# A change to a kernel

A Trainium2 kernel in raw Bass. Each change is traced through the code before it is run; then its result is given, and at the end why.

## The inputs

From the reference program:

~~~python
kernel_name = 'mk_prb_d1_jaxref_r4_9699ae'
_drawn_inputs = setup_inputs
def setup_inputs(seed: int=0):
    np.random.seed(seed)
    _w = jnp.asarray
    def _L0_attn_setup():
        import jax, jax.numpy as jnp
        import numpy as np
        N_HEADS = 16
        D_MODEL = 256
        SEQ_LEN = 512
        BATCH = 4
        key = jax.random.key(seed)
        k1, k2, k3 = jax.random.split(key, 3)
        std = 1.0 / np.sqrt(D_MODEL)
        x = jax.random.normal(k1, (BATCH, SEQ_LEN, D_MODEL), dtype=jnp.float32)
        w_qkv = std * jax.random.normal(k2, (D_MODEL, 3 * D_MODEL), dtype=jnp.float32)
        w_o = std * jax.random.normal(k3, (D_MODEL, D_MODEL), dtype=jnp.float32)
        return {'x': x, 'w_qkv': w_qkv, 'w_o': w_o}
    _L0_attn_in = _L0_attn_setup()
    def _L0_ffn_setup():
        import jax, jax.numpy as jnp
        import numpy as np
        EPS = 1e-09
        key = jax.random.key(seed)
        k1, k2, k3, k4 = jax.random.split(key, 4)
        B, T, H, D, E = (2, 512, 256, 256, 8)
        x = jax.random.normal(k1, (B, T, H), dtype=jnp.float32)
        gate_w = jax.random.normal(k2, (E, H), dtype=jnp.float32) * 0.02
        gate_up_proj = jax.random.normal(k3, (E, H, 2 * D), dtype=jnp.float32) * 0.02
        down_proj = jax.random.normal(k4, (E, D, H), dtype=jnp.float32) * 0.02
        return {'x': x, 'gate_w': gate_w, 'gate_up_proj': gate_up_proj, 'down_proj': down_proj}
    _L0_ffn_in = _L0_ffn_setup()
    _d = {'L0_attn_x': _L0_attn_in['x'], 'L0_attn_w_qkv': _L0_attn_in['w_qkv'], 'L0_attn_w_o': _L0_attn_in['w_o'], 'L0_ffn_gate_w': _L0_ffn_in['gate_w'], 'L0_ffn_gate_up_proj': _L0_ffn_in['gate_up_proj'], 'L0_ffn_down_proj': _L0_ffn_in['down_proj']}
    _x0 = _d['L0_attn_x']
    _d['L0_attn_x'] = jax.random.normal(jax.random.fold_in(jax.random.key(seed), 1), (4, 2048, 256), dtype=_x0.dtype)
    del _x0
    return _d
def setup_inputs(seed=0):
    import zlib
    import numpy as np
    out = dict(_drawn_inputs(seed))
    spreads = {}
    factors = {'L0_ffn_gate_w': 5.39, 'L0_ffn_gate_up_proj': 4.695, 'L0_ffn_down_proj': 4.7}
    for name, (base, spread) in spreads.items():
        noise = np.random.default_rng([zlib.crc32(name.encode()), seed]).standard_normal(out[name].shape)
        drawn = base * np.exp(spread * noise) if base else spread * noise
        out[name] = jnp.asarray(drawn.astype(out[name].dtype))
    for name, factor in factors.items():
        out[name] = (out[name] * factor).astype(out[name].dtype)
    return out
~~~

## The kernel

This version passes the check below. Parts that the changes do not touch are left out, as marked.

~~~python
import concourse.bass as bass
from concourse import mybir
from contextlib import ExitStack
F32 = mybir.dt.float32
BF16 = mybir.dt.bfloat16
I32 = mybir.dt.int32
U32 = mybir.dt.uint32
ALU = mybir.AluOpType
ACT = mybir.ActivationFunctionType
AX = mybir.AxisListType
def wait_alone(eng, sem, value, passed):
    eng.wait_ge(sem, value)
    eng.sem_inc(passed, 1)
BATCH, T, D = 4, 2048, 256
HEADS, HD = 16, 16
TOK = BATCH * T
P = 128
# ... lines 18 to 21 left out
NEG = -1e30
SCALE = 1.0 / 16.0
BLK = 512
JT = BLK // P
NBLK = TOK // BLK
SLOT_TILES = -(-(2 * TOK + EXPERTS * (P - 1)) // P)
SLOT_TILES += -SLOT_TILES % 8
GH = 4
HGS = HEADS // GH
GROUPS = BATCH * HGS
CH = 512
NCH = T // CH
QT = CH // P
VW = 32
Q_TERMS = [0, 0, 1, 1, 0, 2]
K_TERMS = [0, 1, 0, 1, 2, 0]
QK_ROWS = HD * len(Q_TERMS)
SHIFT_ROWS = 3
B_ROWS = QK_ROWS + SHIFT_ROWS
STEPS = [(c, kt) for c in range(NCH) for kt in range(QT * (c + 1))]
NSTEP = len(STEPS)
LAG = 2
RING = 4
def max_units():
    out = []
    for c in range(NCH):
        for r in range(QT):
            qt = QT * c + r
            for slot in range(c):
                out += [(c, slot, qt, [h], slot * CH, CH, False) for h in range(GH)]
            w = (r + 1) * P
            per = {1: 4, 2: 2, 3: 1, 4: 1}[r + 1]
            out += [(c, c, qt, list(range(h, h + per)), c * CH, w, True) for h in range(0, GH, per)]
    return out
UNITS = max_units()
NUNIT = len(UNITS)
def timetable(lead=78, shift_after=2):
    at = [[] for _ in range(NSTEP)]
    ends, done = [], 0
    for c, kt in STEPS:
        done += CH - P * max(0, kt - QT * c)
        ends.append(done)
    total = ends[-1]
    def put(t, kind, n):
        at[t % NSTEP].append((kind, -(t // NSTEP), n))
    work, last = 0, {}
    for n, (c, slot, qt, heads, k0, w, diag) in enumerate(UNITS):
        work += len(heads) * w // GH
        t = next(x for x in range(-NSTEP, NSTEP)
                 if ends[x % NSTEP] + total * (x // NSTEP) + lead * P >= work)
        put(t, "unit", n)
        last[c] = t
    for c in range(NCH):
        put(last[c], "fold", c)
        put(last[c] + shift_after, "shift", c)
        put(max(s for s, (x, _) in enumerate(STEPS) if x == c) + LAG, "evac", c)
    for row in at:
        row.sort(key=lambda x: (["unit", "fold", "evac", "shift"].index(x[0]), x[1], x[2]))
    return at
TABLE = timetable()
# ... lines 82 to 86 left out
def layernorm_qkv(nc, x, w_qkv, gate_w, xn_d, split_d, v_d, logits, ident):
    x_t = x.rearrange("b (n j p) d -> (b n) p j d", j=JT, p=P)
    xn_t = xn_d.rearrange("(n j p) d -> n p j d", j=JT, p=P)
    with ExitStack() as ctx:
        def sb(name, shape, dt=F32):
            return ctx.enter_context(nc.sbuf_tensor(name, shape, dt))
        def sem(name):
            return ctx.enter_context(nc.semaphore(name))
# ... lines 95 to 111 left out
        v_sb = [sb(f"v_sb{u}", [P, HGS, JT, GH * VW]) for u in range(2)]
        pT = ctx.enter_context(nc.psum_tensor("pT", [P, KC, BLK], F32))
        pQK = [ctx.enter_context(nc.psum_tensor(f"pQK{o}", [P, BLK], F32)) for o in range(4)]
        pV = [ctx.enter_context(nc.psum_tensor(f"pV{o}", [P, BLK], F32)) for o in range(2)]
# ... lines 116 to 142 left out
        block = ctx.enter_context(nc.Block())
        def every_block(eng, step):
            step(0, 0, 0)
            step(1, 1, 0)
            with eng.Fori(0, NBLK // 2 - 2) as i:
# ... lines 148 to 156 left out
        def _(sp):
# ... lines 158 to 161 left out
            def step(n, u, k):
                sp.wait_ge(xn_done, n + 1)
                sp.dma_start(xn_t[bass.ds(n, 1)].squeeze(0), xn_sb[u][:, :, :]).then_inc(spilled[u], 16)
                if not (isinstance(n, int) and n >= NBLK - 2):
                    sp.dma_start(x_sb[u][:, :, :], x_t[bass.ds(n + 2, 1)].squeeze(0)).then_inc(x_loaded[u], 16)
                for o in range(4):
                    side, half = o // 2, o % 2
                    sp.wait_ge(lo_done, 4 * n + o + 1)
                    sp.dma_start(split_d[:, side, half * P:half * P + P, bass.ds(n * BLK, BLK)]
                                 .rearrange("t r c -> r t c"), parts[u][:, o, :, :]).then_inc(spilled[u], 16)
                sp.wait_ge(v_copied, 4 * n + 4)
                sp.dma_start(v_d[:, :, bass.ds(n * JT, JT), :].rearrange("g p j w -> p g j w"),
# ... lines 174 to 178 left out
        def _(pool):
            nc.gpsimd.memset(ident[:, :], 0.0).then_inc(ident_zero, 1)
            pool.wait_ge(ident_zero, 1)
            nc.gpsimd.affine_select(out=ident[:, :], in_=ident[:, :], compare_op=ALU.not_equal, fill=1.0,
                                    base=0, pattern=[[-1, P]], channel_multiplier=1).then_inc(ident_ready, 1)
            pool.wait_ge(w_loaded, 32)
            for c in range(KC):
                cols = w_raw[:, c, :].rearrange("p (h t d) -> p t h d", t=3, d=HD)
                for t in range(2):
                    nc.gpsimd.tensor_copy(w_qk[:, c, t, :].rearrange("p (h d) -> p h d", d=HD), cols[:, t])
                nc.gpsimd.tensor_copy(w_vg[:, c, 0:D].rearrange("p (h d) -> p h d", d=HD),
                                      cols[:, 2]).then_inc(w_ready, 1)
# ... lines 191 to 193 left out
            for u in range(2):
                nc.gpsimd.memset(v_sb[u][:, :, :, :].rearrange("p g j (h w) -> p (g j h) w", w=VW)
                                 [:, :, HD:HD + 1], 1.0).then_inc(v_pad, 1)
# ... lines 197 to 247 left out
        def _(act):
# ... lines 249 to 260 left out
            def step(n, u, k):
# ... lines 262 to 272 left out
                for j in range(JT):
                    act.wait_ge(v_done, 4 * n + j + 1)
                    nc.scalar.activation(
                        v_sb[u][:, :, j, :].rearrange("p g (h w) -> p g h w", w=VW)[:, :, :, 0:HD],
                        pV[j % 2][:, 0:D].rearrange("p (g h d) -> p g h d", g=HGS, d=HD), ACT.Copy)
                    nc.scalar.activation(logits[:, bass.ds(n * JT + j, 1), :].squeeze(1),
# ... lines 279 to 281 left out
        def _(pe):
            pe.wait_ge(ident_ready, 1)
            pe.wait_ge(w_loaded, 32)
            for c in range(KC):
                last = nc.tensor.transpose(pV[0][:, c * EXPERTS:(c + 1) * EXPERTS], g_raw[:, c * P:(c + 1) * P],
                                           ident[0:EXPERTS, 0:EXPERTS])
            last.then_inc(gateT_done, 1)
            def transposes(n, u):
# ... lines 290 to 292 left out
                for c in range(KC):
                    for j in range(JT):
                        last = nc.tensor.transpose(pT[:, c, j * P:(j + 1) * P], xn_sb[u][:, j, c * P:(c + 1) * P],
                                                   ident[:, :])
# ... lines 297 to 300 left out
            def step(n, u, k):
                pe.wait_ge(xT_copied, n + 1)
                for o in range(4):
                    side, half = o // 2, o % 2
                    if not is_block(n, 0):
                        pe.wait_ge(rest_done, 4 * n + o - 3)
                    for c in range(KC):
                        last = nc.tensor.matmul(pQK[o][:, :], w_qk[:, c, side, half * P:half * P + P],
                                                xT[u][:, c, :], start=c == 0, stop=c == KC - 1)
                    last.then_inc(qk_done, 1)
                if not is_block(n, NBLK - 1):
                    transposes(n + 1, 1 - u)
                for j in range(JT):
                    if not (is_block(n, 0) and j < 2):
                        pe.wait_ge(v_copied, 4 * n + j - 1)
                    for c in range(KC):
                        last = nc.tensor.matmul(pV[j % 2][:, 0:D + EXPERTS], xT[u][:, c, j * P:(j + 1) * P],
# ... lines 318 to 324 stand in the diff
        def ps(name, shape, dt=F32):
# ... lines 326 to 337 stand in the diff
        shift_r2 = sb("shift_r2", [P, GH * QT])
        shift_p = sb("shift_p", [P, GH, SHIFT_ROWS, QT], BF16)
        shiftT = sb("shiftT", [SHIFT_ROWS * GH * QT, P], BF16)
        oT_sb = [sb(f"oT_sb{u}", [P, CH]) for u in range(2)]
        SENDS = 2 * TOK // P // GROUPS
        slot_now = [sb(f"slot_now{q}", [P, 1], I32) for q in range(SENDS)]
        token_now = [sb(f"token_now{q}", [P, 2], I32) for q in range(SENDS)]
# ... lines 345 to 356 stand in the diff
        pv_done = sem("pv_done")
        ring_written = sem("ring_written")
        ring_read = sem("ring_read")
        shift_max = sem("shift_max")
        shift_step = sem("shift_step")
        shift_loaded = [sem(f"shift_loaded{c}") for c in range(NCH)]
        o_copied = sem("o_copied")
        o_stored = [sem(f"o_stored{u}") for u in range(2)]
# ... lines 365 to 371 stand in the diff
        def every_period(eng, period):
            period(0, 0, 0, "first")
            with eng.Fori(0, GROUPS // 2 - 1) as i:
                period(2 * i + 1, 1, i, "inner")
                period(2 * i + 2, 0, i + 1, "inner")
            period(GROUPS - 1, 1, GROUPS // 2 - 1, "last")
        def items(s, where):
            for kind, rel, n in TABLE[s]:
                if where == "last" and rel > 0 or where == "first" and rel < 0:
                    continue
                yield kind, rel, n
        def before_first():
            return [(kind, n) for row in TABLE for kind, rel, n in row if rel == 1]
        def after_last():
# ... lines 386 to 394 left out
            return RING_PERIOD * g + x, x % PM_RING
        def shift_before(g, rel, c, where):
            rel, c = (rel, c - 1) if c else (rel - 1, NCH - 1)
            if isinstance(g, int) and g + rel < 0:
                return None
            stands = next(r for row in TABLE for kind, r, n in row if (kind, n) == ("shift", c))
            if rel == stands:
                return in_ring(g, "shift", stands, c, where)[0] + 1
            assert rel == stands - 1
            if isinstance(g, int) and g == 0:
                return in_ring(0, "shift", stands, c, "before")[0] + 1
            return in_ring(g - 1, "shift", stands, c, "inner")[0] + 1
        @block.sync
        def _(sp):
# ... lines 409 to 427 stand in the diff
                    sp.dma_start(q_op[v][QK_ROWS:B_ROWS, h, c * CH:(c + 1) * CH].rearrange("r (q p) -> r q p", p=P),
                                 shiftT[h * SHIFT_ROWS * QT:(h + 1) * SHIFT_ROWS * QT, :]).then_inc(shift_loaded[c], 16)
            def store(g, c):
                sp.wait_ge(o_copied, NCH * g + c + 1)
                for h in range(GH):
                    sp.dma_start(o_d[bass.ds(g % HGS * GH + h, 1), :, bass.ds(g // HGS * T + c * CH, CH)].squeeze(0),
# ... lines 434 to 441 stand in the diff
                for c in range(KC):
                    sp.dma_start(to[:, c, :].rearrange("p (e n) -> p e n", e=EXPERTS),
                                 w[:, c * P:(c + 1) * P, :].rearrange("e p n -> p e n")).then_inc(w_preloaded, 16)
            for kind, n in before_first():
                if kind == "shift":
                    send_shift(0, 0, n, in_ring(0, kind, 1, n, "before")[0])
            def period(g, u, k, where):
                for s in range(NSTEP):
                    if s == 0 and where != "last":
                        load_qk(g + 1, 1 - u, None if where == "first" else 2 * NSTEP * g)
                    if s == LAG + 1 and where != "last":
                        load_v(g + 1, 1 - u, None if where == "first" else NSTEP * g)
                    for kind, rel, n in items(s, where):
                        if kind == "shift":
                            send_shift(g + rel, (u + rel) % 2, n, in_ring(g, kind, rel, n, where)[0])
                        if kind == "evac":
                            store(g + rel, n)
            every_period(sp, period)
            for kind, n in after_last():
                if kind == "evac":
                    store(GROUPS - 1, n)
            for u in range(2):
                sp.wait_ge(o_stored[u], STORES * GROUPS * NCH // 2)
# ... lines 465 to 477 stand in the diff
                at = 5 * (NCH * g + c)
                if transposed is not None:
                    pool.wait_ge(ring_written, transposed)
                wait_alone(pool, shift_max, NCH * g + c + 1, passed)
                nc.gpsimd.tensor_copy(shift_p[:, :, 0, :], byhead(shift)).then_inc(shift_step, 1)
                pool.wait_ge(shift_step, at + 1)
                nc.gpsimd.tensor_tensor(byhead(shift_r), byhead(shift), shift_p[:, :, 0, :], ALU.subtract).then_inc(shift_step, 1)
                wait_alone(pool, shift_step, at + 2, passed)
                nc.gpsimd.tensor_copy(shift_p[:, :, 1, :], byhead(shift_r)).then_inc(shift_step, 1)
                pool.wait_ge(shift_step, at + 3)
                nc.gpsimd.tensor_tensor(byhead(shift_r2), byhead(shift_r), shift_p[:, :, 1, :], ALU.subtract).then_inc(shift_step, 1)
                wait_alone(pool, shift_step, at + 4, passed)
                nc.gpsimd.tensor_copy(shift_p[:, :, 2, :], byhead(shift_r2)).then_inc(shift_step, 1)
            def place(g, q, where):
# ... lines 492 to 494 left out
                nc.gpsimd.tensor_copy(slot_now[q][:, :], slots[:, bass.ds(tile, 1), rank])
                nc.gpsimd.tensor_copy(token_now[q][:, :], tokens[:, bass.ds(tile, 1), rank, :].squeeze(1)).then_inc(slot_picked, 1)
                wait_alone(pool, slot_picked, SENDS * g + q + 1, passed)
                nc.gpsimd.indirect_dma_start(slot_d, bass.IndirectOffsetOnAxis(slot_now[q][:, 0:1].bitcast(U32), 0),
# ... lines 499 to 503 left out
            def period(g, u, k, where):
                for s, (c, kt) in enumerate(STEPS):
                    if kt >= QT * c:
# ... lines 507 to 509 left out
                        nc.gpsimd.affine_select(out=tri, in_=tri, compare_op=ALU.is_ge, fill=0.0, base=0,
                                                pattern=[[0, GH], [1, P]], channel_multiplier=-1).then_inc(masked, 1)
# ... lines 512 to 520 left out
        def _(dve):
# ... lines 522 to 527 left out
            def fold(g, c, number):
# ... lines 529 to 531 left out
                nc.vector.tensor_reduce(shift[:, :].rearrange("p (h q) -> p h q", h=GH),
                                        part_max[c % 2][:, :, :, 0:c + 1], AX.X, ALU.max,
                                        negate=True).then_inc(shift_max, 1)
            def shift_copy(g, c, number, bank):
                dve.wait_ge(ring_written, number + 1)
                if not (isinstance(g, int) and g == 0 and c == 0):
                    before = (g, c - 1) if c else (g - 1, NCH - 1)
                    dve.wait_ge(shift_loaded[before[1]], SHIFTS * (before[0] + 1))
                nc.vector.tensor_copy(shiftT[:, :], pM[bank][0:SHIFT_ROWS * GH * QT, 0:P // 2].bitcast(BF16)
                                      ).then_inc(ring_read, 1)
            def do(g, kind, rel, n, where):
                if kind == "unit":
                    unit(n, *in_ring(g, kind, rel, n, where))
                if kind == "shift":
                    shift_copy(g + rel, n, *in_ring(g, kind, rel, n, where))
# ... lines 547 to 554 stand in the diff
                for s in range(NSTEP):
                    for kind, rel, n in items(s, where):
                        do(g, kind, rel, n, where)
            every_period(dve, period)
        @block.scalar
        def _(act):
            def evac(g, c):
                e = NCH * g + c
                act.wait_ge(pv_done, NSTEP * g + max(s for s, (x, _) in enumerate(STEPS) if x == c) + 1)
                if isinstance(g, int) and g == 0:
                    if c >= 2:
                        act.wait_ge(o_stored[c % 2], STORES * (c // 2))
                else:
                    act.wait_ge(o_stored[c % 2], STORES * (2 * g + c // 2))
                nc.scalar.activation(oT_sb[c % 2][:, :], pO[:, :], ACT.Copy).then_inc(o_copied, 1)
            def period(g, u, k, where):
                for s, (c, kt) in enumerate(STEPS):
                    w0 = P * max(0, kt - QT * c)
                    if not (where == "first" and s < RING):
                        act.wait_ge(pv_done, NSTEP * g + s - RING + 1)
                    for pair in range(2):
                        act.wait_ge(scores_done, 2 * (NSTEP * g + s) + pair + 1)
                        nc.scalar.activation(prob[s % RING][:, 2 * pair:2 * pair + 2, w0:CH],
                                             pS[pair][:, :, w0:CH], ACT.Exp, scale=SCALE).then_inc(exp_done, 1)
                    for kind, rel, n in items(s, where):
                        if kind == "evac":
                            evac(g + rel, n)
            every_period(act, period)
            for kind, n in after_last():
                if kind == "evac":
# ... lines 585 to 591 stand in the diff
            def unit(v, kv, n, number, bank):
                c, slot, qt, heads, k0, w, diag = UNITS[n]
                if n == 0:
                    pe.wait_ge(op_loaded[v], OPS * (kv + 1))
                ring_free(number)
                for x, h in enumerate(heads):
                    last = nc.tensor.matmul(pM[bank][:, x * w:(x + 1) * w], q_op[v][0:QK_ROWS, h, qt * P:(qt + 1) * P],
                                            k_op[v][0:QK_ROWS, h, k0:k0 + w], start=True, stop=not diag)
                    if diag:
                        last = nc.tensor.matmul(pM[bank][:, (x + 1) * w - P:(x + 1) * w], ident_b[:, :], mask_b[:, :],
                                                start=False, stop=True)
                last.then_inc(ring_written, 1)
            def shift_transpose(g, c, number, bank):
                ring_free(number)
                wait_alone(pe, shift_step, 5 * (NCH * g + c) + 5, pe_passed)
                nc.tensor.transpose(pM[bank][0:SHIFT_ROWS * GH * QT, 0:P // 2].bitcast(BF16),
                                    shift_p[:, :, :, :].rearrange("p h r q -> p (h r q)"),
                                    ident_b[:, :]).then_inc(ring_written, 1)
# ... lines 610 to 615 stand in the diff
                    pe.wait_ge(exp_done, 2 * (NSTEP * g + s) + pair - 1)
                for x in range(2):
                    h = 2 * pair + x
                    last = nc.tensor.matmul(pS[pair][:, x, w0:CH], k_op[u][:, h, kt * P:(kt + 1) * P],
                                            q_op[u][:, h, c * CH + w0:(c + 1) * CH], start=True, stop=True)
                last.then_inc(scores_done, 1)
            def values(g, u, k, s):
                c, kt = STEPS[s]
                w0 = P * max(0, kt - QT * c)
                if s == 0:
                    pe.wait_ge(v_loaded[u], 16 * (k + 1))
                if kt >= QT * c:
                    pe.wait_ge(masked, NCH * QT * g + kt + 1)
                else:
# ... lines 630 to 632 left out
                for h in range(GH):
                    last = nc.tensor.matmul(pO[h * VW:(h + 1) * VW, w0:CH], v_op[u][:, kt, h, :],
                                            prob[s % RING][:, h, w0:CH], start=kt == 0, stop=kt == QT * (c + 1) - 1,
                                            tile_position=(0, h * VW))
# ... lines 637 to 642 left out
                for s in range(NSTEP):
                    todo = [(rel, n) for kind, rel, n in items(s, where) if kind == "unit"]
                    for slot in range(4):
                        for rel, n in todo[len(todo) * slot // 4:len(todo) * (slot + 1) // 4]:
                            unit((u + rel) % 2, k + (u if rel else 0), n, *in_ring(g, "unit", rel, n, where))
                        if slot < 2:
                            scores(g, u, s, slot, where)
                        elif slot == 2 and s >= LAG:
                            values(g, u, k, s - LAG)
                        elif slot == 2 and where != "first":
                            values(g - 1, 1 - u, k - (1 - u), NSTEP + s - LAG)
                    for kind, rel, n in items(s, where):
                        if kind == "shift":
                            shift_transpose(g + rel, n, *in_ring(g, kind, rel, n, where))
# ... lines 657 to 663 stand in the diff
            return ctx.enter_context(nc.sbuf_tensor(name, shape, dt))
        def sem(name):
            return ctx.enter_context(nc.semaphore(name))
        full = [P, NT, EXPERTS]
        e_int = sb("e_int", full, I32)
        e_less = sb("e_less", full)
        z = sb("z", full)
        ez = sb("ez", full)
        prb = sb("prb", full)
        eq = sb("eq", full)
        cand = sb("cand", full)
        hot = [sb(f"hot{r}", full) for r in range(2)]
        best = [sb(f"best{r}", [P, NT]) for r in range(2)]
        first = sb("first", [P, NT])
# ... lines 678 to 684 left out
        tiles_i = sb("tiles_i", [P, EXPERTS], I32)
        tiles_i2 = sb("tiles_i2", [P, EXPERTS], I32)
        tiles_f = sb("tiles_f", [P, EXPERTS])
        ends = sb("ends", [P, EXPERTS])
        begins = sb("begins", [P, EXPERTS])
        pos = sb("pos", full)
        slot_f = sb("slot_f", [P, NT])
        lower = sb("lower", [P, P])
        ones = sb("ones", [P, P])
        pad = sb("pad", [P, SLOT_TILES, 2], I32)
        j_int = sb("j_int", [1, SLOT_TILES, EXPERTS], I32)
        j_f = sb("j_f", [1, SLOT_TILES, EXPERTS])
        j_ge = sb("j_ge", [1, SLOT_TILES, EXPERTS])
        j_e = sb("j_e", [1, SLOT_TILES])
# ... lines 699 to 704 stand in the diff
        ez_done = sem("ez_done")
        sel_done = sem("sel_done")
        counted = sem("counted")
        pad_sent = sem("pad_sent")
        block = ctx.enter_context(nc.Block())
        def over_experts(x):
            return x[:, :].unsqueeze(2).to_broadcast(full)
        @block.gpsimd
        def _(pool):
            nc.gpsimd.iota(e_int[:, :, :], [[0, NT], [1, EXPERTS]], base=-EXPERTS, channel_multiplier=0).then_inc(made, 1)
            nc.gpsimd.iota(j_int[:, :, :], [[1, SLOT_TILES], [0, EXPERTS]], base=0, channel_multiplier=0).then_inc(made, 1)
            nc.gpsimd.memset(ones[:, :], 1.0).then_inc(made, 1)
            nc.gpsimd.memset(lower[:, :], 1.0).then_inc(made, 1)
            nc.gpsimd.memset(zero[:, :], 0.0).then_inc(made, 1)
            nc.gpsimd.iota(tokens[:, :, :, 0], [[P, NT], [0, 2]], base=0, channel_multiplier=1).then_inc(made, 1)
            nc.gpsimd.iota(tokens[:, :, :, 1], [[P, NT], [TOK, 2]], base=0, channel_multiplier=1).then_inc(made, 1)
            nc.gpsimd.iota(pad[:, :, :], [[0, SLOT_TILES], [2 * TOK, 2]], base=0, channel_multiplier=0).then_inc(made, 1)
# ... lines 722 to 729 stand in the diff
            sp.wait_ge(pad_sent, 16)
        @block.scalar
        def _(act):
            act.wait_ge(z_done, 1)
            nc.scalar.activation(ez[:, :, :], z[:, :, :], ACT.Exp).then_inc(ez_done, 1)
        @block.tensor
        def _(pe):
            pe.wait_ge(filled, 1)
            pe.wait_ge(made, 8)
            pe.wait_ge(sel_done, 1)
            for out, lhsT in ((pBefore, lower), (pTile, ones)):
                nc.tensor.matmul(out[:, :, :].rearrange("p t e -> p (t e)"), lhsT[:, :],
                                 sel[:, :, :].rearrange("p t e -> p (t e)"), start=True, stop=True).then_inc(counted, 1)
        @block.vector
        def _(dve):
# ... lines 745 to 752 left out
            link(V.tensor_reduce(mx[:, :], logits[:, :, :], AX.X, ALU.max))
            V.tensor_tensor(z[:, :, :], logits[:, :, :], over_experts(mx), ALU.subtract).then_inc(z_done, 1)
# ... lines 755 to 775 left out
            for r in range(2):
                link(V.tensor_tensor(weights[:, r, :], tk[r][:, :], inv[:, :], ALU.mult))
# ... lines 778 to 789 left out
            for r in range(2):
                link(V.tensor_tensor(cand[:, :, :], pos[:, :, :], hot[r][:, :, :], ALU.mult))
                link(V.tensor_reduce(slot_f[:, :], cand[:, :, :], AX.X, ALU.add))
                link(V.tensor_copy(slots[:, :, r], slot_f[:, :]))
            link(V.tensor_copy(j_f[:, :, :], j_int[:, :, :]))
            link(V.tensor_tensor(j_ge[:, :, :], j_f[:, :, :],
                                 ends[0:1, :].unsqueeze(1).to_broadcast([1, SLOT_TILES, EXPERTS]), ALU.is_ge))
            link(V.tensor_reduce(j_e[:, :], j_ge[:, :, :], AX.X, ALU.add))
            link(V.tensor_scalar(j_e[:, :], j_e[:, :], float(EXPERTS - 1), None, ALU.min))
            link(V.tensor_copy(tile_expert[:, :], j_e[:, :]))
def experts(nc, xn_d, slot_d, tile_expert, w_gu, w_dn, y_d, ident, x, o_d, sums_d, inv_d, w_o_sb, acc):
# ... lines 801 to 805 left out
    with ExitStack() as ctx:
        def sb(name, shape, dt=F32):
            return ctx.enter_context(nc.sbuf_tensor(name, shape, dt))
        def sem(name):
            return ctx.enter_context(nc.semaphore(name))
# ... lines 811 to 823 left out
        pP = [ctx.enter_context(nc.psum_tensor(f"pP{u}", [P, D], F32)) for u in range(2)]
        pXT = ctx.enter_context(nc.psum_tensor("pXT", [P, KC, P], F32))
        pHT = ctx.enter_context(nc.psum_tensor("pHT", [P, KC, P], F32))
        pGU = [ctx.enter_context(nc.psum_tensor(f"pGU{u}", [P, 2 * FF], F32)) for u in range(2)]
        pY = [ctx.enter_context(nc.psum_tensor(f"pY{u}", [P, 512], F32)) for u in range(2)]
# ... lines 829 to 851 left out
        block = ctx.enter_context(nc.Block())
        def every_tile(eng, step):
            for n in range(GI):
                step(n, n, 0)
            with eng.Fori(0, SLOT_TILES // GI - 2) as i:
# ... lines 857 to 866 left out
        def _(sp):
            def load(ring, loaded, n, r):
                sp.dma_start(ring[r][:, :], slot_d[bass.ds(n * P, P), :]).then_inc(loaded[r], 16)
            sp.dma_start(sums[:, :], sums_d.rearrange("h (a t) -> (h a) t", a=P // HEADS)).then_inc(sums_loaded, 16)
# ... lines 871 to 876 left out
            def load_block(m):
                sp.dma_start(acc[:, bass.ds(m * JT, JT), :], x_t[bass.ds(m, 1)].squeeze(0)).then_inc(block_loaded, 16)
                cols = bass.ds(m * BLK, BLK)
                for c in range(KC):
                    heads = slice(c * HC, (c + 1) * HC)
                    sp.dma_start(o_in[:, c, :], o_d[heads, :, cols]).then_inc(block_loaded, 16)
                    sp.dma_start(inv_in[:, c, :], inv_d[heads, cols].unsqueeze(1).to_broadcast([HC, HD, BLK])
# ... lines 884 to 898 left out
        def _(pool):
            def gather(n, r, k):
# ... lines 901 to 903 left out
                nc.gpsimd.indirect_dma_start(xg[r][:, :], None, xn_d,
                                             bass.IndirectOffsetOnAxis(src[r][:, 0:1].bitcast(U32), 0),
# ... lines 906 to 908 left out
            def scatter(n, r, k):
                pool.wait_ge(y_copied, n + 1)
                wait_alone(pool, dst_loaded[r], 16 * (k + 1), passed)
                nc.gpsimd.indirect_dma_start(y_d, bass.IndirectOffsetOnAxis(dst[r][:, 1:2].bitcast(U32), 0),
# ... lines 913 to 950 left out
        def _(dve):
# ... lines 952 to 954 left out
            def divide(q, k):
# ... lines 956 to 959 left out
                cols = slice(q * P, (q + 1) * P)
                nc.vector.tensor_tensor(oT[q % 2][:, :, :], o_in[:, :, cols], inv_in[:, :, cols], ALU.mult).then_inc(oT_done, 1)
            def add(q, k):
                t = JT * (k - 1) + q
                dve.wait_ge(proj_done, FREE + t + 1)
                part = acc[:, bass.ds(t, 1), :].squeeze(1)
                nc.vector.tensor_tensor(part, pP[q % 2][:, :], part, ALU.add).then_inc(proj_added, 1)
# ... lines 967 to 985 left out
        def _(pe):
            pe.sem_inc(proj_done, FREE)
            def transpose_x(n, r, k):
# ... lines 989 to 991 left out
                for c in range(KC):
                    last = nc.tensor.transpose(pXT[:, c, :], xg[r][:, c * P:(c + 1) * P], ident[:, :])
                last.then_inc(xT_done, 1)
            def gate_up_half(n, u, e, c):
# ... lines 996 to 999 left out
                last = nc.tensor.matmul(pGU[u][:, :], xgT[u][:, c, :], w_gu[:, c, bass.ds(e * (2 * FF), 2 * FF)],
# ... lines 1001 to 1003 left out
            def transpose_h(n, u):
# ... lines 1005 to 1007 left out
                for c in range(KC):
                    last = nc.tensor.transpose(pHT[:, c, :], hid[u][:, c * P:(c + 1) * P], ident[:, :])
                last.then_inc(hidT_done, 1)
            def down_product(n, u, e):
# ... lines 1012 to 1014 left out
                for c in range(KC):
                    last = nc.tensor.matmul(pY[u][:, 0:D], hidT[u][:, c, :], w_dn[:, c, bass.ds(e * D, D)],
                                            start=c == 0, stop=c == KC - 1)
                last.then_inc(y_done, 1)
            def expert_of(n):
                return nc.tensor.value_load(tile_expert[0:1, bass.ds(n, 1)], min_val=0, max_val=EXPERTS - 1)
# ... lines 1021 to 1045 left out
def combine(nc, y_d, weights, acc, out):
# ... lines 1047 to 1049 left out
    with ExitStack() as ctx:
        def sem(name):
            return ctx.enter_context(nc.semaphore(name))
        ys = [[ctx.enter_context(nc.sbuf_tensor(f"ys{q}_{r}", [P, JT, D], F32)) for r in range(2)] for q in range(RB)]
# ... lines 1054 to 1057 left out
        block = ctx.enter_context(nc.Block())
        def every_block(eng, step):
            for n in range(RB):
                step(n, n, 0)
            with eng.Fori(0, NBLK // RB - 1) as i:
# ... lines 1063 to 1065 left out
        def _(sp):
            def step(n, q, k):
                if not isinstance(n, int):
                    sp.wait_ge(added, n - RB + 1)
                for r in range(2):
                    sp.dma_start(ys[q][r][:, :, :], y_t[r, bass.ds(n, 1)].squeeze(0)).then_inc(y_loaded[q], 16)
            every_block(sp, step)
        @block.vector
        def _(dve):
            def step(n, q, k):
                dve.wait_ge(y_loaded[q], 32 * (k + 1))
                for r in range(2):
                    for j in range(JT):
                        tile = acc[:, bass.ds(n * JT + j, 1), :].squeeze(1)
                        last = nc.vector.scalar_tensor_tensor(tile, ys[q][r][:, j, :],
                                                              weights[:, r, bass.ds(n * JT + j, 1)], tile,
# ... lines 1082 to 1088 left out
        def _(act):
            def step(n, q, k):
                act.wait_ge(added, n + 1)
                act.dma_start(out_t[bass.ds(n, 1)].squeeze(0), acc[:, bass.ds(n * JT, JT), :]).then_inc(stored, 16)
            every_block(act, step)
            act.wait_ge(stored, 16 * NBLK)
def program(nc, x, w_qkv, w_o, gate_w, gate_up, down, out):
    xn_d = nc.dram_tensor("xn_d", (TOK, D), F32, kind="Internal").ap()
    split_d = nc.dram_tensor("split_d", (3, 2, HEADS * HD, TOK), BF16, kind="Internal").ap()
    v_d = nc.dram_tensor("v_d", (HGS, P, TOK // P, GH * VW), F32, kind="Internal").ap()
    o_d = nc.dram_tensor("o_d", (HEADS, HD, TOK), F32, kind="Internal").ap()
    sums_d = nc.dram_tensor("sums_d", (HEADS, TOK), F32, kind="Internal").ap()
    inv_d = nc.dram_tensor("inv_d", (HEADS, TOK), F32, kind="Internal").ap()
    slot_d = nc.dram_tensor("slot_d", (SLOT_TILES * P, 2), I32, kind="Internal").ap()
    y_d = nc.dram_tensor("y_d", (2 * TOK, D), F32, kind="Internal").ap()
    with ExitStack() as ctx:
        def sb(name, shape, dt=F32):
            return ctx.enter_context(nc.sbuf_tensor(name, shape, dt))
        ident = sb("ident", [P, P])
        weights = sb("weights", [P, 2, TOK // P])
        tile_expert = sb("tile_expert", [1, SLOT_TILES], I32)
        w_o_sb = sb("w_o_sb", [P, KC, D])
        w_gu = sb("w_gu", [P, KC, EXPERTS * 2 * FF])
        w_dn = sb("w_dn", [P, KC, EXPERTS * D])
        with ExitStack() as upto_attention:
            def sb1(name, shape, dt=F32):
# ... lines 1115 to 1124 stand in the diff
            combine(nc, y_d, weights, acc, out)
_INS = ["L0_attn_x", "L0_attn_w_qkv", "L0_attn_w_o", "L0_ffn_gate_w", "L0_ffn_gate_up_proj", "L0_ffn_down_proj"]
def kernel(**inputs):
    import numpy as np
    import concourse.bacc as bacc
    from concourse import mybir as mb
    from concourse.bass_utils import run_bass_kernel_spmd as run
    nc = bacc.Bacc("TRN2", target_bir_lowering=False, num_devices=1)
    arrays, args = {}, []
    for name in _INS:
        a = np.ascontiguousarray(inputs[name])
        arrays[f"in_{name}"] = a
        args.append(nc.dram_tensor(f"in_{name}", a.shape, mb.dt.from_np(a.dtype), kind="ExternalInput").ap())
    out = nc.dram_tensor("out_dram", (BATCH, T, D), F32, kind="ExternalOutput").ap()
    program(nc, *args, out)
    return run(nc, [arrays], core_ids=[0]).results[0]["out_dram"]
~~~

## The check

Each version is built for the chip and then run in the instruction-level simulator with its race detector on. The run must end, and the outputs must be finite and agree with the reference within bounds. A version can fail by a data race, a semaphore race, a deadlock, NaN or inf, wrong values, a read of memory that it has not written, or a refusal by the build. The simulator fills memory that was never written with NaN and refuses most reads of bytes that still belong to an earlier tile.

## Change 1, to the kernel above

~~~diff
--- before.py
+++ after.py
@@ -318,7 +318,30 @@
                                                 w_vg[:, c, :], start=c == 0, stop=c == KC - 1)
                     last.then_inc(v_done, 1)
             every_block(pe, step)
-def attention(nc, split_d, v_d, o_d, sums_d, slots, tokens, slot_d, preload):
+OPS = 16 * 2 * len(Q_TERMS)
+class FirstOperands:
+    def __init__(self, nc, ctx):
+        def sb(name, shape, dt=F32):
+            return ctx.enter_context(nc.sbuf_tensor(name, shape, dt))
+        self.q = sb("q_op0", [B_ROWS, GH, T], BF16)
+        self.k = sb("k_op0", [B_ROWS, GH, T], BF16)
+        self.v = sb("v_op0", [P, T // P, GH, VW])
+        self.ident = sb("ident_b", [P, P], BF16)
+        self.mask = sb("mask_b", [P, P], BF16)
+        self.qk_loaded = ctx.enter_context(nc.semaphore("op_loaded0"))
+        self.v_loaded = ctx.enter_context(nc.semaphore("v_loaded0"))
+def load_qk_of(eng, split_d, g, q, k, loaded):
+    rows = bass.ds(g % HGS * (GH * HD), GH * HD)
+    cols = bass.ds(g // HGS * T, T)
+    for side, (op, terms) in enumerate(((q, Q_TERMS), (k, K_TERMS))):
+        for t, part in enumerate(terms):
+            eng.dma_start(op[t * HD:(t + 1) * HD, :, :],
+                          split_d[part, side, rows, cols].rearrange("(h d) c -> d h c", d=HD)).then_inc(loaded, 16)
+def load_v_of(eng, v_d, g, v, loaded):
+    eng.dma_start(v[:, :, :, :].rearrange("p k h w -> p k (h w)"),
+                  v_d[bass.ds(g % HGS, 1), :, bass.ds(g // HGS * (T // P), T // P), :].squeeze(0)
+                  ).then_inc(loaded, 16)
+def attention(nc, first_ops, split_d, v_d, o_d, sums_d, slots, tokens, slot_d, preload):
     with ExitStack() as ctx:
         def sb(name, shape, dt=F32):
             return ctx.enter_context(nc.sbuf_tensor(name, shape, dt))
@@ -326,12 +349,11 @@
             return ctx.enter_context(nc.psum_tensor(name, shape, dt))
         def sem(name):
             return ctx.enter_context(nc.semaphore(name))
-        q_op = [sb(f"q_op{u}", [B_ROWS, GH, T], BF16) for u in range(2)]
-        k_op = [sb(f"k_op{u}", [B_ROWS, GH, T], BF16) for u in range(2)]
-        v_op = [sb(f"v_op{u}", [P, T // P, GH, VW]) for u in range(2)]
+        q_op = [first_ops.q, sb("q_op1", [B_ROWS, GH, T], BF16)]
+        k_op = [first_ops.k, sb("k_op1", [B_ROWS, GH, T], BF16)]
+        v_op = [first_ops.v, sb("v_op1", [P, T // P, GH, VW])]
+        ident_b, mask_b = first_ops.ident, first_ops.mask
         prob = [sb(f"prob{r}", [P, GH, CH]) for r in range(RING)]
-        ident_b = sb("ident_b", [P, P], BF16)
-        mask_b = sb("mask_b", [P, P], BF16)
         part_max = [sb(f"part_max{u}", [P, GH, QT, NCH]) for u in range(2)]
         shift = sb("shift", [P, GH * QT])
         shift_r = sb("shift_r", [P, GH * QT])
@@ -345,12 +367,11 @@
         pS = [ps(f"pS{u}", [P, 2, CH]) for u in range(2)]
         pM = [ps(f"pM{u}", [P, CH]) for u in range(PM_RING)]
         pO = ps("pO", [P, CH])
-        consts = sem("consts")
         passed = sem("passed")
         pe_passed = sem("pe_passed")
-        consts_b = sem("consts_b")
-        op_loaded = [sem(f"op_loaded{u}") for u in range(2)]
-        v_loaded = [sem(f"v_loaded{u}") for u in range(2)]
+        ones_set = sem("ones_set")
+        op_loaded = [first_ops.qk_loaded, sem("op_loaded1")]
+        v_loaded = [first_ops.v_loaded, sem("v_loaded1")]
         scores_done = sem("scores_done")
         exp_done = sem("exp_done")
         masked = sem("masked")
@@ -365,7 +386,6 @@
         w_preloaded = sem("w_preloaded")
         slot_picked = sem("slot_picked")
         slot_sent = [sem(f"slot_sent{q}") for q in range(SENDS)]
-        OPS = 16 * 2 * len(Q_TERMS)
         SHIFTS = 16 * GH
         STORES = 16 * (GH + 1)
         block = ctx.enter_context(nc.Block())
@@ -409,19 +429,11 @@
             def load_qk(g, v, wait):
                 if wait is not None:
                     sp.wait_ge(scores_done, wait)
-                rows = bass.ds(g % HGS * (GH * HD), GH * HD)
-                cols = bass.ds(g // HGS * T, T)
-                for side, (op, terms) in enumerate(((q_op[v], Q_TERMS), (k_op[v], K_TERMS))):
-                    for t, part in enumerate(terms):
-                        sp.dma_start(op[t * HD:(t + 1) * HD, :, :],
-                                     split_d[part, side, rows, cols].rearrange("(h d) c -> d h c", d=HD)
-                                     ).then_inc(op_loaded[v], 16)
+                load_qk_of(sp, split_d, g, q_op[v], k_op[v], op_loaded[v])
             def load_v(g, v, wait):
                 if wait is not None:
                     sp.wait_ge(pv_done, wait)
-                sp.dma_start(v_op[v][:, :, :, :].rearrange("p k h w -> p k (h w)"),
-                             v_d[bass.ds(g % HGS, 1), :, bass.ds(g // HGS * (T // P), T // P), :].squeeze(0)
-                             ).then_inc(v_loaded[v], 16)
+                load_v_of(sp, v_d, g, v_op[v], v_loaded[v])
             def send_shift(g, v, c, number):
                 sp.wait_ge(ring_read, number + 1)
                 for h in range(GH):
@@ -434,8 +446,6 @@
                                  oT_sb[c % 2][h * VW:h * VW + HD, :]).then_inc(o_stored[c % 2], 16)
                 sp.dma_start(sums_d[bass.ds(g % HGS * GH, GH), bass.ds(g // HGS * T + c * CH, CH)],
                              oT_sb[c % 2][HD:P:VW, :]).then_inc(o_stored[c % 2], 16)
-            load_qk(0, 0, None)
-            load_v(0, 0, None)
             (w_o_sb, w_o), *expert_weights = preload
             sp.dma_start(w_o_sb[:, :, :], w_o.rearrange("(c p) n -> p c n", p=P)).then_inc(w_preloaded, 16)
             for to, w in expert_weights:
@@ -465,13 +475,7 @@
             sp.wait_ge(w_preloaded, 16 * 5)
         @block.gpsimd
         def _(pool):
-            nc.gpsimd.memset(ident_b[:, :], 0.0).then_inc(consts, 1)
-            nc.gpsimd.memset(mask_b[:, :], 0.0).then_inc(consts, 1)
-            pool.wait_ge(consts, 2)
-            nc.gpsimd.affine_select(out=ident_b[:, :], in_=ident_b[:, :], compare_op=ALU.not_equal, fill=1.0,
-                                    base=0, pattern=[[-1, P]], channel_multiplier=1).then_inc(consts_b, 1)
-            nc.gpsimd.affine_select(out=mask_b[:, :], in_=mask_b[:, :], compare_op=ALU.is_ge, fill=NEG,
-                                    base=0, pattern=[[-1, P]], channel_multiplier=1).then_inc(consts_b, 1)
+            nc.gpsimd.memset(k_op[1][QK_ROWS:B_ROWS, :, :], 1.0).then_inc(ones_set, 1)
             def byhead(x):
                 return x[:, :].rearrange("p (h q) -> p h q", h=GH)
             def split_shift(g, c, transposed):
@@ -547,8 +551,6 @@
                 if kind == "fold":
                     last_unit = max(m for m, x in enumerate(UNITS) if x[0] == n)
                     fold(g + rel, n, in_ring(g, "unit", rel, last_unit, where)[0])
-            for u in range(2):
-                nc.vector.memset(k_op[u][QK_ROWS:B_ROWS, :, :], 1.0).then_inc(consts_b, 1)
             for kind, n in before_first():
                 do(-1, kind, 1, n, "before")
             def period(g, u, k, where):
@@ -585,7 +587,6 @@
                     evac(GROUPS - 1, n)
         @block.tensor
         def _(pe):
-            pe.wait_ge(consts_b, 4)
             def ring_free(number):
                 if not (isinstance(number, int) and number < PM_RING):
                     pe.wait_ge(ring_read, number - PM_RING + 1)
@@ -610,6 +611,8 @@
             def scores(g, u, s, pair, where):
                 c, kt = STEPS[s]
                 w0 = P * max(0, kt - QT * c)
+                if s == 0 and pair == 0 and u == 1 and where != "last":
+                    pe.wait_ge(ones_set, 1)
                 if kt == 0 and pair == 0:
                     pe.wait_ge(shift_loaded[c], SHIFTS * (g + 1))
                 if not (where == "first" and s == 0):
@@ -657,7 +660,7 @@
             every_period(pe, period)
             for s in range(NSTEP - LAG, NSTEP):
                 values(GROUPS - 1, 1, GROUPS // 2 - 1, s)
-def route(nc, logits, weights, slots, tokens, tile_expert, slot_d):
+def route(nc, logits, weights, slots, tokens, tile_expert, slot_d, first_ops, split_d, v_d):
     NT = TOK // P
     with ExitStack() as ctx:
         def sb(name, shape, dt=F32):
@@ -699,6 +702,8 @@
         pBefore = ctx.enter_context(nc.psum_tensor("pBefore", full, F32))
         pTile = ctx.enter_context(nc.psum_tensor("pTile", full, F32))
         made = sem("made")
+        consts = sem("consts")
+        consts_b = sem("consts_b")
         filled = sem("filled")
         chain = sem("chain")
         z_done = sem("z_done")
@@ -722,8 +727,21 @@
             pool.wait_ge(made, 4)
             nc.gpsimd.affine_select(out=lower[:, :], in_=lower[:, :], compare_op=ALU.is_gt, fill=0.0, base=0,
                                     pattern=[[1, P]], channel_multiplier=-1).then_inc(filled, 1)
+            ident_b, mask_b = first_ops.ident, first_ops.mask
+            nc.gpsimd.memset(ident_b[:, :], 0.0).then_inc(consts, 1)
+            nc.gpsimd.memset(mask_b[:, :], 0.0).then_inc(consts, 1)
+            pool.wait_ge(consts, 2)
+            nc.gpsimd.affine_select(out=ident_b[:, :], in_=ident_b[:, :], compare_op=ALU.not_equal, fill=1.0,
+                                    base=0, pattern=[[-1, P]], channel_multiplier=1).then_inc(consts_b, 1)
+            nc.gpsimd.affine_select(out=mask_b[:, :], in_=mask_b[:, :], compare_op=ALU.is_ge, fill=NEG,
+                                    base=0, pattern=[[-1, P]], channel_multiplier=1).then_inc(consts_b, 1)
+            pool.wait_ge(consts_b, 2)
+            nc.gpsimd.memset(first_ops.k[QK_ROWS:B_ROWS, :, :], 1.0).then_inc(consts_b, 1)
         @block.sync
         def _(sp):
+            load_qk_of(sp, split_d, 0, first_ops.q, first_ops.k, first_ops.qk_loaded)
+            load_v_of(sp, v_d, 0, first_ops.v, first_ops.v_loaded)
+            sp.wait_ge(consts_b, 3)
             sp.wait_ge(made, 8)
             sp.dma_start(slot_d.rearrange("(p n) c -> p (n c)", p=P),
                          pad[:, :, :].rearrange("p n c -> p (n c)")).then_inc(pad_sent, 16)
@@ -1115,10 +1133,11 @@
                 return upto_attention.enter_context(nc.sbuf_tensor(name, shape, dt))
             slots = sb1("slots", [P, TOK // P, 2], I32)
             tokens = sb1("tokens", [P, TOK // P, 2, 2], I32)
+            first_ops = FirstOperands(nc, upto_attention)
             with nc.sbuf_tensor("logits", [P, TOK // P, EXPERTS], F32) as logits:
                 layernorm_qkv(nc, x, w_qkv, gate_w, xn_d, split_d, v_d, logits, ident)
-                route(nc, logits, weights, slots, tokens, tile_expert, slot_d)
-            attention(nc, split_d, v_d, o_d, sums_d, slots, tokens, slot_d,
+                route(nc, logits, weights, slots, tokens, tile_expert, slot_d, first_ops, split_d, v_d)
+            attention(nc, first_ops, split_d, v_d, o_d, sums_d, slots, tokens, slot_d,
                       [(w_o_sb, w_o), (w_gu, gate_up), (w_dn, down)])
         with nc.sbuf_tensor("acc", [P, TOK // P, D], F32) as acc:
             experts(nc, xn_d, slot_d, tile_expert, w_gu, w_dn, y_d, ident, x, o_d, sums_d, inv_d, w_o_sb, acc)
~~~

### Trace

1. The hunks in order.
- `OPS`, `FirstOperands`, `load_qk_of`, `load_v_of` move to module level: SBUF `q_op0`, `k_op0`, `v_op0`, `ident_b`, `mask_b`, semaphores `op_loaded0`, `v_loaded0`.
- `attention` takes slot 0 of `q_op`, `k_op`, `v_op` and both constants from `first_ops`.
- `consts`, `consts_b` leave `attention`; `ones_set` is new.
- The local `OPS` goes.
- `load_qk`, `load_v` call the helpers.
- `load_qk(0, 0, None)`, `load_v(0, 0, None)` are removed.
- Pool: the constant fills and `pool.wait_ge(consts, 2)` go; a memset of `k_op[1][96:99]` comes.
- DVE: both ones memsets are removed.
- PE: `pe.wait_ge(consts_b, 4)` is removed.
- `scores` gains `pe.wait_ge(ones_set, 1)`.
- `route` gains parameters, `consts`, `consts_b`, the constant fills, a memset of `first_ops.k[96:99]`, the group 0 loads and `sp.wait_ge(consts_b, 3)`.
- `program` allocates `first_ops` ahead of `logits`.

2. Is there room in SBUF while `first_ops` lives through all three blocks? Bytes per partition: `q_op0` 4 × 2048 × 2 = 16384, `k_op0` 16384, `v_op0` 16 × 4 × 32 × 4 = 8192, two constants 512, together 41472. The set in `attention` is the same as before, so its peak stays. Long-lived tensors, with KC 2, EXPERTS 8, FF 256: `w_gu` 32768, `w_dn` 16384, `w_o_sb` 2048, `ident` 512, `weights` 512, `tile_expert` 544, `slots` 512, `tokens` 1024, `logits` 2048: 56352, and 97824 with `first_ops`. The Trainium skill, "SBUF — State Buffer", gives about 208 KiB usable, which leaves about 112 KiB. The printed tensors of `route` are about eleven of 2 KiB and three of 4352 bytes, far inside that. In `layernorm_qkv`, `v_sb` is 16 KiB; by the shapes in use `x_sb`, `xn_sb` and `xT` take about 8 KiB each, `parts` 2 × 4 × 3 × 512 × 2 = 24 KiB, the weights about 12 KiB: near 76 KiB. Lines 95 to 111 are left out, so the total cannot be formed. The visible part fits with some 35 KiB over.

3. Are the new operands legal? `QK_ROWS` = 96, `B_ROWS` = 99, so the memsets cover partitions 96 to 98 of a bf16 SBUF tile, starting on a quadrant boundary. The Trainium skill, "GPSIMD Engine Reference", lists `memset` among the engine's operations and bars it only from PSUM; these tiles are SBUF. The helper DMAs are bf16 to bf16 and F32 to F32 from SP, with no cast. The helpers keep the indices: g = 0 gives rows 0 to 63, columns 0 to 2047, and 12 DMAs × 16 = 192 = `OPS`.

4. Pool ordering in `route`. Two memsets bring `consts` to 2; `pool.wait_ge(consts, 2)` stands before both selects, and 2 is reachable only with both. The selects bring `consts_b` to 2. Could the third increment meet the wait for 2? It is attached to the memset issued after `pool.wait_ge(consts_b, 2)`, so the value 2 means both selects. `sp.wait_ge(consts_b, 3)` is the full count. The neighbour before, the select on `lower`, touches another tile. Nothing on Pool waits on SP, so the later `pad` store is delayed and no cycle forms.

5. Do the group 0 loads collide with the memset on `first_ops.k`? The DMAs write partitions `t * HD:(t + 1) * HD` for t = 0 to 5, that is 0 to 95; the memset writes 96 to 98. The bytes are disjoint. The sources `split_d` and `v_d` are stored in `layernorm_qkv` with increments on `spilled[u]`; the closing lines 174 to 178 are left out. `route` opens its own `nc.Block()` after that one ends, and its DVE stream reads `logits` from it over the same boundary.

6. The loads get no wait on their own semaphores in `route`: its SP stream waits for `consts_b`, `made` and `pad_sent`, never for `op_loaded0`. Is any byte or semaphore given up under them? The tiles and both semaphores belong to `upto_attention`, which closes after `attention`. The first readers wait: `unit` with n = 0, v = 0, kv = 0 does `pe.wait_ge(op_loaded[v], OPS * (kv + 1))` for 192, and `values` at s = 0, u = 0, k = 0 waits `v_loaded[0]` ≥ 16. The Trainium skill, "DMA: Bandwidth & Descriptors", says only the full count means the data has landed; 192 and 16 are the full counts. What a block end does to a semaphore owned outside it the Trainium skill does not say; the printed lines hold no clear.

7. Counts over the loop. Slot 0 is loaded for groups 0, 2, …, 14. Period g = 1 (u = 1, k = 0) issues `load_qk(2, 0, 2 * NSTEP * 1)` after `scores_done` ≥ 80, which follows the wait for 192 on PE. Its rel = 1 units use v = 0, kv = 0 + 1, waiting 384. Period 13 (k = 6) gives kv = 7, waiting 1536 = 8 × 192. The totals agree: one load in `route`, seven in `attention`.

8. The removed `pe.wait_ge(consts_b, 4)` covered four writes. Three of them, `ident_b`, `mask_b` and the ones of `k_op0`, now finish in `route`, where `sp.wait_ge(consts_b, 3)` holds SP, and so the end of the block, until all are complete. PE reads them first in the next block: `mask_b` in the diagonal units, `ident_b` there and in `shift_transpose`, rows 96 to 98 in `scores` of period 0.

9. The fourth write is the ones of `k_op[1]`. Who reads those rows first? `unit` reads `k_op[v][0:QK_ROWS, ...]` only, so the early units on slot 1 during period 0 miss them. `scores` reads `k_op[u][:, h, ...]`, all 99 rows, first with u = 1 in `period(2 * i + 1, 1, i, "inner")`, i = 0, s = 0, pair = 0, where the new condition holds and PE waits `ones_set` ≥ 1. There is one increment, so the wait has one meaning; trips i = 1 to 6 pass it again at once. The "last" period has u = 1 and skips the wait, but `GROUPS // 2 - 1` = 7 trips precede it on the same engine. The load into `k_op[1]` at s = 0 of period 0 writes rows 0 to 95, apart from the memset.

10. Did other engines lean on the removed Pool wait? After the new memset Pool goes to `split_shift`, which touches `shift`, `shift_r`, `shift_r2`, `shift_p` behind `shift_max`, none shared with `k_op[1]`. DVE lost no wait, only two memsets. `send_shift` writes `q_op[0][96:99]`, disjoint from the rows 0 to 95 in flight, and comes after `ring_read`.

11. Weighing. No printed line gives a race, a miscount or an unwritten read. Two points rest on unseen matter: the SBUF total of `layernorm_qkv` with 41472 more bytes, and DMAs whose semaphores are waited for only past the end of `route`. The riskiest new access is PE reading `q_op0` and `k_op0` loaded in the earlier block, closed by `pe.wait_ge(op_loaded[v], OPS * (kv + 1))`. The version is expected to pass.

Verdict before the run: it passes the check (chance of passing: 70 in 100).

### Result

The version failed with a data race.

~~~text
RaceCondition: Serialization hazard (Pool instruction with Q7 core 0 writing SBUF partitions 96-111 then Pool instruction with Q7 core 6 writing SBUF partitions 96-111): the earlier instruction is Pool instruction #96 and engine Pool is only synchronized with Pool instructions through #95 when the current instruction issues; two Q7 cores both reading, or both writing, the same 16 SBUF partitions at the same time can corrupt data and hang the Pool engine (seen on trn2 hardware). Make the Pool engine wait for the earlier instruction's completion before it issues the current one.
Earlier instruction:
I-2012 :  PL Memset out=[dt.bfloat16@k_op1_set+786432:[[8192, 3], [1, 8192]]] mode=Const constant=16256  update:S[ones_set]++1
Current instruction:
I-2015 :  PL TensorCopy out=[dt.bfloat16@shift_p_set:[[48, 128], [12, 4], [1, 4]]] in=[dt.float32@shift_set:[[16, 128], [1, 16]]]  update:S[shift_step]++1
~~~

## Trying a fix

The message sets Pool memset #96 (`k_op1`, `ones_set`) against the `tensor_copy` into `shift_p`. Pool's cores are counted from the operand's start partition, so the memset of `k_op[1][QK_ROWS:B_ROWS, :, :]`, starting at 96, is core 0's work on partitions 96-111. The copy starts at 0, so core 6 writes 96-111. Between them Pool waits on `shift_max`, which says nothing of the memset, so Pool is synchronized only through #95. The moved memset line set this off: the DVE had done it. Step 10 asked only about shared tiles. A repair must make Pool wait for `ones_set`; directly after the memset that covers every later Pool instruction. The memset of `first_ops.k` needs no such line: it ends Pool's stream in `route`, where SP waits for `consts_b` at 3.

~~~diff
--- before.py
+++ after.py
@@ -477,4 +477,5 @@
         def _(pool):
             nc.gpsimd.memset(k_op[1][QK_ROWS:B_ROWS, :, :], 1.0).then_inc(ones_set, 1)
+            pool.wait_ge(ones_set, 1)
             def byhead(x):
                 return x[:, :].rearrange("p (h q) -> p h q", h=GH)
~~~

The memset's own increment is the only one on `ones_set`, so a Pool wait for 1 orders memset #96 before the first `shift_p` copy. It depends on no other engine, so no cycle forms, and PE's wait for 1 keeps its meaning. No space is added. The remaining risk is a fault the early stop hid, chiefly around the group 0 loads, whose semaphores are waited for only past the end of `route`; their full-count waits make that unlikely. Chance of passing: 87 in 100.

The patched version passed the check.

The passing run confirms the cause: with `pool.wait_ge(ones_set, 1)` in place, the race is gone and no second fault shows in the simulator; the patched version was not run on a chip. The wait is a real cure, since Pool now holds later work until the memset completes. It gives up only the overlap of that memset with later Pool instructions, and the change keeps everything it set out to do. The try's "A repair must make Pool wait for `ones_set`" is too strong: filling `k_op[1]` on `nc.vector`, as before the change, would also take this pair of instructions off Pool.

## Why change 1 failed

The rule comes from the message: two Q7 cores must not both write, or both read, the same 16 partitions at once, even in different tiles. The Trainium skill, "GPSIMD Engine Reference", agrees that consecutive Pool instructions are no barrier between cores. Before the change this memset ran on `nc.vector`, and Pool's fills covered all 128 partitions. The message reports corruption and Pool hangs seen on trn2.

The trace in hindsight. Step 10 stood on the failing pair and closed it on bytes: "none shared with `k_op[1]`." It assumed that disjoint tiles need no order on Pool. The diff held a hint: the twin memset in `route` stands behind `pool.wait_ge(consts_b, 2)`, is the last Pool instruction there, and `sp.wait_ge(consts_b, 3)` awaits it. Step 4 examined the Pool wait only as a count, and it passed the select on `lower` by the same insufficient test, that it "touches another tile", though no fault was reported there. Step 3 cited the GPSIMD page for legality and skipped its warning that cores start the next instruction on their own; that warning called for the question. Step 11's "No printed line gives a race" was false, and the access it named riskiest, PE reading `q_op0` and `k_op0`, was not the one that failed; the patched version passes with it unchanged. The counts recompute: 41472, 56352, 97824, 192, 384, 1536.

To carry over. When a change puts an instruction on Pool or moves its start partition, look for other Pool instructions whose operands start at a different partition, so that different cores may serve the same 16 partitions. Where both write, or both read, those partitions, even in different tiles, Pool must not issue the later one before a wait or a drain that implies the earlier one's completion. A wait by the consumer engine alone does not give that order.
